# A change to a kernel

A Trainium2 kernel in raw Bass. Each change is traced through the code before it is run; then its result is given, and at the end why.

## The inputs

From the reference program:

~~~python
kernel_name = 'mk_decoder_preln_d2_seqx_r4_6f22cf'
~~~

The reference program's inputs, by name, type and shape:

~~~text
x: float32 [2, 512, 512]
ctx_2048: float32 [2, 1024, 512]
L0_attn_W_in: float32 [2048, 512]
L0_attn_conv_w: float32 [1024, 1024]
L0_attn_W_x: float32 [160, 1024]
L0_attn_W_dt: float32 [1024, 128]
L0_attn_b_dt: float32 [1024]
L0_attn_D: float32 [1024]
L0_attn_W_out: float32 [512, 1024]
L0_xattn_wq: float32 [512, 512]
L0_xattn_bq: float32 [512]
L0_xattn_wkv: float32 [1024, 512]
L0_xattn_bkv: float32 [1024]
L0_xattn_wp: float32 [512, 512]
L0_xattn_bp: float32 [512]
L0_ffn_sw1: float32 [256, 512]
L0_ffn_swg: float32 [256, 512]
L0_ffn_sw2: float32 [512, 256]
L0_ffn_rw1: float32 [16, 256, 128]
L0_ffn_rwg: float32 [16, 256, 128]
L0_ffn_rw2: float32 [16, 128, 256]
L0_ffn_Wg: float32 [16, 512]
L0_ffn_Wdown: float32 [128, 512]
L0_ffn_Wup: float32 [512, 128]
L0_ffn_biases: float32 [16]
L1_attn_qkv_w: float32 [6144, 512]
L1_attn_out_w: float32 [512, 2048]
L1_attn_gate_w: float32 [2048, 512]
L1_attn_norm_w: float32 [2048]
L1_xattn_Wq: float32 [512, 512]
L1_xattn_Wg: float32 [512, 512]
L1_xattn_bg: float32 [512]
L1_xattn_Wkv: float32 [1024, 512]
L1_xattn_Wo: float32 [512, 512]
L1_ffn_gate_w: float32 [2048, 512]
L1_ffn_up_w: float32 [2048, 512]
L1_ffn_down_w: float32 [512, 2048]
~~~

## The kernel

This version passes the check below. Parts that the changes do not touch are left out, as marked.

~~~python
import numpy as np
import concourse.bass as bass
from concourse import mybir
F32 = mybir.dt.float32
BF16 = mybir.dt.bfloat16
U32 = mybir.dt.uint32
F32R = mybir.dt.float32r
ALU = mybir.AluOpType
ACT = mybir.ActivationFunctionType
AX = mybir.AxisListType
P = 128
TOK, DM = 1024, 512
TT, KD = TOK // P, DM // P
BANK = 512
# ... lines 15 to 30 left out
class Core:
    def __init__(self, nc, dram, out):
# ... lines 33 to 39 left out
        self.stats = self.at("stats", [P, TT, 6], F32, 48.75)
# ... lines 41 to 45 left out
        self.ps = nc.alloc_psum_tensor("ps", [P, 8, BANK], F32)
        self.w_rows = nc.dram_tensor("w_rows", (16, TOK), F32, kind="Internal").ap()
        self.f_rows = nc.dram_tensor("f_rows", (len(FJOBS), P, KD, BANK), F32, kind="Internal").ap()
    def at(self, name, shape, dt, kb):
        off = self.base + int(kb * 1024)
        return self.nc.alloc_sbuf_tensor_at(name, shape, dt, offset=off)
    def sem(self, name):
        s = self.nc.alloc_semaphore(name)
        self.stage_sems.append(s)
# ... lines 55 to 78 left out
def layernorm_dve(c, tag, aggr_done, rstd_done, normed):
    nc, dve = c.nc, c.nc.vector
    stats_done = c.sem(f"{tag}_stats_done")
    for t in range(TT):
        nc.vector.bn_stats(c.stats[:, t, :], c.x[:, t, :]).then_inc(stats_done, 1)
    for t in range(TT):
        dve.wait_ge(stats_done, t + 1)
        nc.vector.bn_aggr(c.mv[:, t, :], c.stats[:, t, :]).then_inc(aggr_done, 1)
# ... lines 87 to 89 left out
    for t in range(TT):
        nc.vector.tensor_scalar(c.xn[:, t, :], c.x[:, t, :], c.mv[:, t, 0:1], c.rstd[:, t:t + 1],
                                ALU.subtract, ALU.mult).then_inc(normed, 1)
class TileNorm:
    def __init__(self, c, tag):
        self.c = c
        self.stats_done, self.aggr_done, self.var_done, self.rstd_done, self.normed = (
            c.sem(f"{tag}_{n}") for n in ("stats_done", "aggr_done", "var_done", "rstd_done", "normed"))
    def measure_dve(self, dve, t):
        c, nc = self.c, self.c.nc
        nc.vector.bn_stats(c.stats[:, t, :], c.x[:, t, :]).then_inc(self.stats_done, 1)
        dve.wait_ge(self.stats_done, t + 1)
        nc.vector.bn_aggr(c.mv[:, t, :], c.stats[:, t, :]).then_inc(self.aggr_done, 1)
# ... lines 103 to 109 left out
    def scale_by_blocks(self, dve, t):
        c, nc = self.c, self.c.nc
        dve.wait_ge(self.rstd_done, t + 1)
        nc.vector.tensor_scalar(by_blocks(c.xn[:, t, :]), in_order(c.x[:, t, :]), c.mv[:, t, 0:1], c.rstd[:, t:t + 1],
                                ALU.subtract, ALU.mult).then_inc(self.normed, 1)
    def scale_dve(self, dve, t):
        c, nc = self.c, self.c.nc
        dve.wait_ge(self.rstd_done, t + 1)
        nc.vector.tensor_scalar(c.xn[:, t, :], c.x[:, t, :], c.mv[:, t, 0:1], c.rstd[:, t:t + 1],
                                ALU.subtract, ALU.mult).then_inc(self.normed, 1)
def norm_and_transpose(c, tag, extra_pe=None, extra_act=None):
    nc = c.nc
    normed, turned = c.sem(f"{tag}_normed"), c.sem(f"{tag}_turned")
    moved_act, moved_dve = c.sem(f"{tag}_moved_act"), c.sem(f"{tag}_moved_dve")
    aggr_done, rstd_done = c.sem(f"{tag}_aggr_done"), c.sem(f"{tag}_rstd_done")
    with nc.Block() as block:
# ... lines 126 to 129 left out
        def _(dve):
            layernorm_dve(c, tag, aggr_done, rstd_done, normed)
# ... lines 132 to 144 left out
        def _(pe):
            for t in range(TT):
                pe.wait_ge(normed, t + 1)
# ... lines 148 to 150 left out
def norm_and_split(c, tag, high, low):
    aggr_done, rstd_done, normed = c.sem(f"{tag}_aggr_done"), c.sem(f"{tag}_rstd_done"), c.sem(f"{tag}_normed")
    turn_and_split(c, tag, high, low, (aggr_done, rstd_done, normed))
# ... lines 154 to 213 left out
def mixer(c):
# ... lines 215 to 239 left out
    normed, aggr_done, rstd_done = c.sem("a_normed"), c.sem("a_aggr_done"), c.sem("a_rstd_done")
# ... lines 241 to 249 left out
    with nc.Block() as block:
# ... lines 251 to 275 left out
        def _(act):
# ... lines 277 to 279 left out
            for j in range(2 * KD):
# ... lines 281 to 283 left out
                if 4 <= j < 6:
                    half = slice((j - 4) * BANK, (j - 3) * BANK)
                    act.wait_ge(in_z, 16)
                    nc.scalar.activation(winz_parts[0][:, :, half], winzT[:, :, half], ACT.Copy).then_inc(wz_high, 1)
# ... lines 288 to 293 left out
        def _(dve):
            for i, (_, src, dst) in enumerate(SPLITS):
# ... lines 296 to 299 left out
            layernorm_dve(c, "a", aggr_done, rstd_done, normed)
            for j in range(2 * KD):
# ... lines 302 to 305 left out
                if 4 <= j < 6:
                    half = slice((j - 4) * BANK, (j - 3) * BANK)
                    dve.wait_ge(wz_high, j - 3)
                    nc.vector.tensor_tensor(winz_parts[1][:, :, half], winzT[:, :, half],
                                            winz_parts[0][:, :, half].bitcast(F32), ALU.subtract).then_inc(wz_low, 1)
# ... lines 311 to 315 left out
    JOBS = [(n, m) for n in range(HALVES) for m in range(KI)]
# ... lines 317 to 326 left out
    with nc.Block() as block:
# ... lines 328 to 346 left out
        def _(pe):
            for j, (n, m) in enumerate(JOBS):
# ... lines 349 to 374 left out
        def _(act):
# ... lines 376 to 381 left out
            for j, (n, m) in enumerate(JOBS):
# ... lines 383 to 399 left out
        def _(dve):
            dve.wait_ge(in_d, 16)
            for j, (n, m) in enumerate(JOBS):
# ... lines 403 to 420 left out
                if n == 1 and 2 <= m < 4:
                    for t in range(2 * m - 4, 2 * m - 2):
                        dve.wait_ge(norm.normed, t + 1)
# ... lines 424 to 473 left out
class TokenNorm:
    def __init__(self, c, tag):
        self.c = c
        self.stats_done, self.aggr_done, self.var_done, self.rstd_done, self.normed = (
            c.sem(f"{tag}_{n}") for n in ("stats_done", "aggr_done", "var_done", "rstd_done", "normed"))
        self.measured = self.groups = self.rooted = 0
    def measure_dve(self, dve, t):
        c, nc = self.c, self.c.nc
        self.measured += 1
        nc.vector.bn_stats(c.stats[:, t, :], c.x[:, t, :]).then_inc(self.stats_done, 1)
        dve.wait_ge(self.stats_done, self.measured)
        nc.vector.bn_aggr(c.mv[:, t, :], c.stats[:, t, :]).then_inc(self.aggr_done, 1)
# ... lines 486 to 494 left out
    def scale_dve(self, dve, t, group):
        c = self.c
        dve.wait_ge(self.rstd_done, group)
        c.nc.vector.tensor_scalar(c.xn[:, t, :], c.x[:, t, :], c.mv[:, t, 0:1], c.rstd[:, t:t + 1],
                                  ALU.subtract, ALU.mult).then_inc(self.normed, 1)
class AttentionStart:
    def __init__(self, c):
        self.wkT = c.at("b_wkT", [P, KD, DM], F32, 52)
        self.ctxT = c.at("b_ctxT_first", [P, 2, KD, CHUNK], F32, 60)
        self.wvT = c.at("b_wvT", [P, KD, DM], F32, 68)
        self.wk_parts = [c.at("b_wk_high", [P, KD, DM], F32R, 132), c.at("b_wk_low", [P, KD, DM], F32R, 140)]
        self.wv_parts = [c.at("b_wv_high", [P, KD, DM], F32R, 180), c.at("b_wv_low", [P, KD, DM], F32R, 188)]
        self.ctx_parts = [c.at("b_ctx_high_first", [P, 2, KD, CHUNK], F32R, 16),
                          c.at("b_ctx_low_first", [P, 2, KD, CHUNK], F32R, 24)]
        self.bv = c.at("b_bv", [P, DM], F32, 196)
        self.bq = c.at("b_bq", [P, KD], F32, 50.0625)
        self.bk = c.at("b_bk", [P, KD], F32, 50.125)
        self.sx = c.at("b_sx", [P, TT], F32, 50.1875)
        self.sx_inv = c.at("b_sx_inv", [P, TT], F32, 50.5)
def cross_attention(c):
    nc, start = c.nc, c.start
    H, DH, KEYS = 16, 32, 1024
    KT = KEYS // P
    KF = c.at("b_KF", [P, KD, CTX], F32, 52)
    V = c.at("b_V", [P, CTX // P, H, DH], F32, 84)
    wk_parts, wv_parts, bv, bq, bk, sx = start.wk_parts, start.wv_parts, start.bv, start.bq, start.bk, start.sx
    wq = c.at("b_wq", [P, KD, DM], F32, 100)
    wp = c.at("b_wp", [P, KD, DM], F32, 108)
    wqT = c.at("b_wqT", [P, KD, DM], BF16, 116)
    wq_int = c.at("b_wq_int", [P, KD, DM], BF16, 120)
    wp_int = c.at("b_wp_int", [P, KD, DM], BF16, 124)
    sx_row = c.at("b_sx_row", [P, TOK], F32, 128)
    xq = c.at("b_xq", [P, TT, DM], BF16, 148)
    xqF = c.at("b_xqF", [P, KD, TOK], BF16, 156)
    q_raw = c.at("b_q_raw", [P, 2, BANK], F32, 164)
    ctxT = c.at("b_ctxT", [P, 2, KD, CHUNK], F32, 168)
    ctx_parts = [c.at("b_ctx_high", [P, 2, KD, CHUNK], F32R, 32), c.at("b_ctx_low", [P, 2, KD, CHUNK], F32R, 40)]
    qF = c.at("b_qF", [P, KD, TOK], F32, 16)
    o = c.at("b_o", [P, TT, DM], F32, 32)
    bp = c.at("b_bp", [P, DM], F32, 46)
    kS = [c.at(f"b_kS{i}", [P, 4, KEYS], F32R, kb) for i, kb in enumerate((116, 132))]
    qS = [c.at(f"b_qS{i}", [P, 4, BANK], F32R, kb) for i, kb in enumerate((148, 168))]
# ... lines 537 to 543 stand in the diff
    nm_parts = c.at("b_nm_parts", [16, 2, 2, P], F32R, 204.75)
    nm = c.at("b_nm", [P, 2, 16], F32, 206.75)
    oinv = c.at("b_oinv", [P, 2, 4, 2], F32, 206.875)
    mark = c.at("b_mark", [1, 1], F32, 206.9375)
    last_max = c.at("b_last_max", [P, TT // 2], F32, 207)
    so_inv = c.at("b_so_inv", [P, TT], F32, 207.0625)
    oq = c.at("b_oq", [P, TT, DM], BF16, 84)
    oqF = c.at("b_oqF", [P, KD, TOK], BF16, 92)
    tmp = [c.at("b_tmp", [P, 2, DM], F32, 76), c.at("b_tmp_late", [P, 2, DM], F32, 128)]
    swq = c.at("b_swq", [P, KD], F32, 50.25)
    swp = c.at("b_swp", [P, KD], F32, 50.3125)
    so = c.at("b_so", [P, TT], F32, 50.375)
    NC = CTX // CHUNK
    PER = CHUNK // P
    in_wq, in_wp, in_bp = c.sem("b_in_wq"), c.sem("b_in_wp"), c.sem("b_in_bp")
    in_ctx = [c.sem(f"b_in_ctx{slot}") for slot in range(2)]
    ctx_high, ctx_low = c.sem("b_ctx_high"), c.sem("b_ctx_low")
    k_done, k_moved, v_done, v_moved = (c.sem(f"b_{n}") for n in ("k_done", "k_moved", "v_done", "v_moved"))
    x_max, x_scaled, x_rounded, x_int = (c.sem(f"b_{n}") for n in ("x_max", "x_scaled", "x_rounded", "x_int"))
    wq_ready, wp_ready = c.sem("b_wq_ready"), c.sem("b_wp_ready")
    turned, turned_act, turned_dve = c.sem("b_turned"), c.sem("b_turned_act"), c.sem("b_turned_dve")
    spread, spread_moved = c.sem("b_spread"), c.sem("b_spread_moved")
    scales_ready = c.sem("b_scales_ready")
    q_done, q_scaled, q_ready = c.sem("b_q_done"), c.sem("b_q_scaled"), c.sem("b_q_ready")
    first_norm = TokenNorm(c, "b_ln")
    SOURCES = ([(xq, xqF, t) for t in range(TT)] + [(wq_int, wqT, m) for m in range(KD)]
               + [(wp_int, wpT, m) for m in range(KD)])
    X_TURNS = TT + KD
    def turn_target(j):
        _, dst, m = SOURCES[j]
        return dst[:, :, m * P:(m + 1) * P]
    def turned_bank(j):
        return c.ps[:, j % 4, 0:BANK // 2].bitcast(BF16).rearrange("p (k t) -> p k t", k=KD)
    def context_parts(n):
        return [x[:, n % 2] for x in (start.ctx_parts if n < 2 else ctx_parts)]
    GROUPS = [(b, f) for b in range(2) for f in range(KD)]
    NG, QT = len(GROUPS), BANK // P
    UNITS = 4 * QT
    PAIRS = 2 * NG
# ... lines 583 to 589 stand in the diff
    split_done, split_low, v_ready = c.sem("b_split_done"), c.sem("b_split_low"), c.sem("b_v_ready")
    job_done, job_read = c.sem("b_job_done"), c.sem("b_job_read")
    nm_split, ones_set, vones_set = (c.sem(f"b_{n}") for n in ("nm_split", "ones_set", "vones_set"))
    st_done, exp_done, av_done = (c.sem(f"b_{n}") for n in ("st_done", "exp_done", "av_done"))
    o_moved, inv_done = c.sem("b_o_moved"), c.sem("b_inv_done")
    SLOTS = 2 * TURNS_PER * 2
    LEAD, TURN_AT = 6, 11
    JOBS, JOBS_AT = [("max", 0, u) for u in range(UNITS)] + [("turn", 0, 0)], []
# ... lines 598 to 626 stand in the diff
    o_max, o_scaled, o_rounded = c.sem("b_o_max"), c.sem("b_o_scaled"), c.sem("b_o_rounded")
    added, stats_done, aggr_done, var_done, rstd_done, normed = (
        c.sem(f"c_ln_{n}") for n in ("added", "stats_done", "aggr_done", "var_done", "rstd_done", "normed"))
    oturned, oturned_moved, out_done, out_scaled, xturned, x_moved = (
        c.sem(f"b_{n}") for n in ("oturned", "oturned_moved", "out_done", "out_scaled", "xturned", "x_moved"))
    def token_rows(t):
        return slice(t * P, (t + 1) * P)
    def as_bf16(bank):
        return c.ps[:, bank, 0:BANK // 2].bitcast(BF16).rearrange("p (k t) -> p k t", k=KD)
# ... lines 636 to 641 stand in the diff
            sp.dma_start(kS[s_][place * DH:(place + 1) * DH, h, :].bitcast(F32),
                         k_parts[rows, part, :].bitcast(F32)).then_inc(in_st[s_][h], 16)
        for place, part in enumerate((0, 1, 0)):
            sp.dma_start(qS[s_][place * DH:(place + 1) * DH, h, :].bitcast(F32),
                         q_parts[rows, part, :].bitcast(F32)).then_inc(in_st[s_][h], 16)
    def maxima_rows(sp, g):
        s_ = g % 2
        sp.wait_ge(nm_split, 2 * (g + 1))
        for part in range(2):
            for h in range(4):
                sp.dma_start(qS[s_][96 + part:97 + part, h, :].bitcast(F32),
                             nm_parts[h * QT:(h + 1) * QT, s_, part, :].bitcast(F32)).then_inc(in_rows[s_], 16)
    def maximum_pe(pe, j):
        _, g, u = JOBS[j]
        h, t, s_, banks = u // QT, u % QT, g % 2, 2 * (j % 2)
        if t == 0:
            pe.wait_ge(in_st[s_][h], 96 * (g // 2 + 1))
        for n in range(2):
            last = nc.tensor.matmul(c.ps[:, banks + n, :], qS[s_][0:96, h, t * P:(t + 1) * P],
                                    kS[s_][0:96, h, n * BANK:(n + 1) * BANK], start=True, stop=True)
        return last
    def turn_maxima_pe(pe, j):
        _, g, _ = JOBS[j]
        pe.wait_ge(job_read, JOBS.index(("max", g, UNITS - 1)) + 1)
        return nc.tensor.transpose(c.ps[0:16, 2 * (j % 2), 0:P], nm[:, g % 2, :], c.ident[:])
    def maximum_dve(j):
        _, g, u = JOBS[j]
        banks = 2 * (j % 2)
        nc.vector.tensor_reduce(nm[:, g % 2, u:u + 1], c.ps[:, banks:banks + 2, :], AX.XY, ALU.max,
                                negate=True).then_inc(job_read, 1)
    def turn_maxima_dve(dve, j):
        _, g, _ = JOBS[j]
        moved = c.ps[0:16, 2 * (j % 2), 0:P]
        if g >= 2:
            dve.wait_ge(in_rows[g % 2], 128 * (g // 2))
# ... lines 677 to 682 left out
    def split_group(pool, g, part):
# ... lines 684 to 689 left out
        if part < 2:
            nc.gpsimd.tensor_copy(parts[:, 0, :], src).then_inc(split_done, 1)
        else:
            pool.wait_ge(split_done, 2 + 4 * (g - 1) + part - 1)
            nc.gpsimd.tensor_tensor(parts[:, 1, :], src, parts[:, 0, :].bitcast(F32), ALU.subtract).then_inc(split_done, 1)
    QJOBS = 2 * KD
    FIRST_AT = {n: list(range(lo, hi)) for n, lo, hi in ((4, 0, 2), (5, 2, 8), (6, 8, 14), (7, 14, 17))}
    with nc.Block() as block:
        @block.sync
        def _(sp):
# ... lines 700 to 711 left out
            sp.wait_ge(split_done, 2)
# ... lines 713 to 722 left out
        def _(pe):
# ... lines 724 to 788 left out
            for n in range(4, NC):
                units = [(keys, m) for m in range(KD)] + [(values, i) for i in range(PER)]
                jobs = list(FIRST_AT[n])
                for at, (product, i) in enumerate(units):
# ... lines 793 to 796 left out
        def _(act):
# ... lines 798 to 810 left out
            def move_turned(first, last):
                for j in range(first, last, 2):
# ... lines 813 to 833 left out
            nc.scalar.activation(k_parts[:, 0, :], KF[:, 0, 0:KEYS], ACT.Copy).then_inc(split_done, 1)
            nc.scalar.activation(q_parts[:, 0, :], qF[:, 0, 0:BANK], ACT.Copy).then_inc(split_done, 1)
# ... lines 836 to 845 left out
        def _(dve):
# ... lines 847 to 858 left out
            def move_turned(first, last):
                for j in range(first + 1, last, 2):
# ... lines 861 to 870 left out
            for t in range(4, TT):
                if t == TT - 1:
                    first_norm.scale_dve(dve, t, 1)
                    dve.wait_ge(first_norm.normed, 1)
# ... lines 875 to 910 left out
            dve.wait_ge(split_done, 1)
            nc.vector.tensor_tensor(k_parts[:, 1, :], KF[:, 0, 0:KEYS], k_parts[:, 0, :].bitcast(F32), ALU.subtract).then_inc(split_low, 1)
            dve.wait_ge(split_done, 2)
# ... lines 914 to 916 left out
            nc.vector.memset(VS[:], 1.0).then_inc(vones_set, 1)
            dve.wait_ge(q_ready, QJOBS)
            nc.vector.memset(kS[0][96:98, :, :].bitcast(F32), 1.0).then_inc(ones_set, 1)
            for n in range(4, NC):
                jobs = list(FIRST_AT[n])
                units = [(None, m) for m in range(KD)] + [(move_value, i) for i in range(PER)]
                for at, (move, i) in enumerate(units):
# ... lines 924 to 929 left out
    with nc.Block() as block:
        @block.gpsimd
        def _(pool):
            def values(q):
# ... lines 934 to 936 left out
                if q >= 2:
                    pool.wait_ge(av_done, KT * (q - 1))
                for hh in range(2):
                    nc.gpsimd.tensor_copy(VS[:, 2 * (q % 2) + hh, 0:KT * VW].rearrange("p (k d) -> p k d", k=KT)[:, :, 0:DH],
                                          V[:, b * KT:(b + 1) * KT, 4 * f + 2 * (q % 2) + hh, :]).then_inc(v_ready, 1)
            values(0)
            for g in range(NG):
                values(2 * g + 1)
                if g + 2 < NG:
                    for part in range(4):
                        split_group(pool, g + 2, part)
                if g == 6:
                    pool.wait_ge(var_done, 1)
                    nc.gpsimd.tensor_tensor(c.rstd[:, 0:4], c.var_eps[:, 0:4], c.neg_half[:, 0:4], ALU.pow).then_inc(rstd_done, 1)
                if g + 1 < NG:
                    values(2 * g + 2)
            for t in range(4, TT):
                pool.wait_ge(var_done, t - 2)
                nc.gpsimd.tensor_tensor(c.rstd[:, t:t + 1], c.var_eps[:, t:t + 1], c.neg_half[:, t:t + 1],
                                        ALU.pow).then_inc(rstd_done, 1)
            for i in range(2):
                head.low_down(pool, i)
        @block.sync
        def _(sp):
            def stack(g, h):
                sp.wait_ge(split_done, 2 + 4 * g)
                if g >= 2:
                    sp.wait_ge(st_done, TILES * (g - 2) + 2 * KT * (h // 2 + 1))
                split_rows(sp, g, h)
            sp.dma_start(bp[:], c.dram["b_bp"].partition_broadcast(P)).then_inc(in_bp, 16)
            for g in range(NG):
                for h in range(2):
                    if g + 1 < NG:
                        stack(g + 1, h)
                if g >= 1:
                    maxima_rows(sp, g)
                for h in range(2, 4):
                    if g + 1 < NG:
                        stack(g + 1, h)
                if g == 5:
                    head.load_shared(sp)
            sp.wait_ge(st_done, NT)
            head.load_down(sp)
            head.load_up(sp, 0)
            sp.wait_ge(av_done, KT * PAIRS)
            head.load_up(sp, 1)
            head.store_routes(sp)
            sp.wait_ge(head.r2_low, 2)
        @block.tensor
        def _(pe):
            def turn_output(t, bank):
                pe.wait_ge(o_rounded, 2 * (t + 1))
                for k in range(KD):
                    last = nc.tensor.transpose(as_bf16(bank)[:, k, :], oq[:, t, k * P:(k + 1) * P], c.identb[:])
                return last
            def project_output(t, bank):
                for k in range(KD):
                    last = nc.tensor.matmul(c.ps[:, bank, :], oqF[:, k, token_rows(t)], wpT[:, k, :],
                                            start=k == 0, stop=k == KD - 1)
                return last
            def turn_x(t, bank):
                pe.wait_ge(normed, t + 1)
                for k in range(KD):
                    last = nc.tensor.transpose(c.ps[:, bank, k * P:(k + 1) * P], c.xn[:, t, k * P:(k + 1) * P], c.ident[:])
                return last
            def job(j):
                kind, g, u = JOBS[j]
                banks = 2 * (j % 2)
                if j >= 2:
                    pe.wait_ge(job_read, j - 1)
                if kind == "max":
                    last = maximum_pe(pe, j)
                elif kind == "turn":
                    last = turn_maxima_pe(pe, j)
                elif kind == "spread":
                    for m in range(KD):
                        last = nc.tensor.matmul(c.ps[:, banks, m * P:(m + 1) * P],
                                                swp[:, m:m + 1].to_broadcast([P, P]), c.ident[:], start=True, stop=True)
                elif kind == "oturn":
                    last = turn_output(g, banks)
                elif kind == "oproj":
                    pe.wait_ge(job_read, JOBS.index(("oturn", g, 0)) + 1)
                    last = project_output(g, banks)
                elif kind == "xturn":
                    last = turn_x(g, banks)
                else:
                    pe.wait_ge(o_moved, g + 1)
                    for t in range(QT):
                        last = nc.tensor.transpose(c.ps[:, banks, t * P:(t + 1) * P], oT[:, t * P:(t + 1) * P], c.ident[:])
                last.then_inc(job_done, 1)
            def scores(n):
                q, k, hh = tile_of(n)
                g, h = q // 2, 2 * (q % 2) + hh
                if n % TILES == 0:
                    pe.wait_ge(in_rows[g % 2], 128 * (g // 2 + 1))
                if g == 1 and n % TILES == 0:
                    pe.wait_ge(ones_set, 2)
                if n >= BANKS:
                    pe.wait_ge(exp_done, n - BANKS + 1)
                nc.tensor.matmul(c.ps[:, 4 + n % BANKS, :], kS[g % 2][0:98, h, k * P:(k + 1) * P], qS[g % 2][0:98, h, :],
                                 start=True, stop=True).then_inc(st_done, 1)
            def weigh(n):
                q, k, _ = tile_of(n)
                if k == 0:
                    pe.wait_ge(v_ready, 2 * (q + 1))
                    if q >= 1:
                        pe.wait_ge(o_moved, q)
# ... lines 1044 to 1063 stand in the diff
                pe.wait_ge(oturned_moved, t - 3)
                project_output(t, t - 4).then_inc(out_done, 1)
            def late_turn_x(t):
                turn_x(t, t - 4).then_inc(xturned, 1)
            pe.wait_ge(exp_done, NT)
            pe.wait_ge(job_read, JOBS.index(("xturn", 3, 0)) + 1)
            head.logits(pe, 0)
            job(LAST_PAIR)
            head.logits(pe, 1)
            pe.wait_ge(o_moved, PAIRS)
            head.latent(pe, 0)
            late_turn_output(4)
            head.shared(pe, 0, "sg")
            for t in range(5, TT):
                late_turn_output(t)
            late_project_output(4)
            head.shared(pe, 0, "s1")
            for t in range(5, TT):
                late_project_output(t)
            late_turn_x(4)
            head.shared(pe, 1, "sg")
            late_turn_x(5)
            head.shared(pe, 1, "s1")
            late_turn_x(6)
            for t in (2, 3):
                head.logits(pe, t)
            late_turn_x(7)
            pe.wait_ge(x_moved, 2)
            for t in (4, 5):
                head.logits(pe, t)
            pe.wait_ge(x_moved, 4)
            for t in (6, 7):
                head.logits(pe, t)
            head.latent(pe, 1)
            head.shared(pe, 2, "sg")
            head.shared(pe, 2, "s1")
            head.shared(pe, 3, "sg")
            head.turn_routes(pe)
            head.shared(pe, 3, "s1")
        @block.scalar
        def _(act):
            def move_result(q):
                act.wait_ge(av_done, KT * (q + 1))
                if q >= 1:
                    act.wait_ge(job_done, JOBS.index(("pair", q - 1, 0)) + 1)
                nc.scalar.activation(oT[:], c.ps[:, 7, :], ACT.Copy).then_inc(o_moved, 1)
            for n in range(NT):
# ... lines 1111 to 1118 stand in the diff
                act.wait_ge(oturned, t - 3)
                nc.scalar.activation(oqF[:, :, token_rows(t)], as_bf16(t - 4), ACT.Copy).then_inc(oturned_moved, 1)
            def late_move_x(t):
                act.wait_ge(xturned, t - 3)
                nc.scalar.activation(c.xF[:, :, token_rows(t)], c.ps[:, t - 4, :].rearrange("p (k t) -> p k t", k=KD),
                                     ACT.Copy).then_inc(x_moved, 1)
            head.high_latent(act, 0)
            late_move_output(4)
            head.square_gate(act, 0)
            for t in range(5, TT):
                late_move_output(t)
            head.high_down(act, 0)
            late_move_x(4)
            head.square_gate(act, 1)
            late_move_x(5)
            late_move_x(6)
            late_move_x(7)
            head.high_down(act, 1)
            act.wait_ge(out_done, 4)
            head.high_weights(act, 0)
            head.probabilities(act)
            head.high_latent(act, 1)
            head.high_weights(act, 1)
            head.square_gate(act, 2)
            head.high_weights(act, 2)
            head.square_gate(act, 3)
            head.move_routes(act)
            head.high_weights(act, 3)
        @block.vector
        def _(dve):
            def four(half):
                return slice(4 * half, 4 * half + 4)
            def scales(half):
                dve.wait_ge(o_max, 4 + 6 * half)
                nc.vector.tensor_scalar(so[:, four(half)], so[:, four(half)], 1.0 / 127.0, 1e-8, ALU.mult,
                                        ALU.max).then_inc(o_scaled, 1)
                dve.wait_ge(o_scaled, 2 * half + 1)
                nc.vector.reciprocal(so_inv[:, four(half)], so[:, four(half)]).then_inc(o_scaled, 1)
            def rounded(t):
# ... lines 1158 to 1165 left out
            def residual(t):
                dve.wait_ge(biased, TT)
                nc.vector.tensor_tensor(c.x[:, t, :], c.x[:, t, :], tmp[t // 4][:, t % 2, :], ALU.add).then_inc(added, 1)
            def stats(t):
                dve.wait_ge(added, t + 1)
                nc.vector.bn_stats(c.stats[:, t, :], c.x[:, t, :]).then_inc(stats_done, 1)
                dve.wait_ge(stats_done, t + 1)
                nc.vector.bn_aggr(c.mv[:, t, :], c.stats[:, t, :]).then_inc(aggr_done, 1)
            def variance(tiles):
                dve.wait_ge(aggr_done, tiles.stop)
                nc.vector.tensor_scalar(c.var_eps[:, tiles], c.mv[:, tiles, 1], 1e-5, None, ALU.add).then_inc(var_done, 1)
            def scale_x(t):
                dve.wait_ge(rstd_done, max(1, t - 2))
                nc.vector.tensor_scalar(c.xn[:, t, :], c.x[:, t, :], c.mv[:, t, 0:1], c.rstd[:, t:t + 1],
                                        ALU.subtract, ALU.mult).then_inc(normed, 1)
            def step(kind, t):
                if kind == "maxima":
                    dve.wait_ge(job_read, JOBS.index(("pair", 7, 0)) + 1)
                    nc.vector.tensor_reduce(so[:, t:t + 1], o[:, t, :], AX.X, ALU.max, apply_absolute_value=True).then_inc(o_max, 1)
                elif kind == "scales":
                    scales(0)
                elif kind == "rounded":
                    dve.wait_ge(v_ready, 16)
                    rounded(t)
                elif kind == "residual":
                    dve.wait_ge(job_read, JOBS.index(("oproj", t, 0)) + 1)
                    residual(t)
                elif kind == "stats":
                    stats(t)
                elif kind == "variance":
                    variance(four(0))
                elif kind == "normed":
# ... lines 1198 to 1205 left out
            def job(j):
                kind, g, u = JOBS[j]
                banks = 2 * (j % 2)
                dve.wait_ge(job_done, j + 1)
                if kind == "max":
                    maximum_dve(j)
                elif kind == "turn":
                    turn_maxima_dve(dve, j)
                elif kind == "spread":
                    nc.vector.tensor_copy(swp_row[:], c.ps[:, banks, :]).then_inc(job_read, 1)
                elif kind == "oturn":
                    nc.vector.tensor_copy(oqF[:, :, token_rows(g)], as_bf16(banks)).then_inc(job_read, 1)
                elif kind == "oproj":
                    scale_output(g, banks).then_inc(job_read, 1)
                elif kind == "xturn":
                    nc.vector.tensor_copy(c.xF[:, :, token_rows(g)],
                                          c.ps[:, banks, :].rearrange("p (k t) -> p k t", k=KD)).then_inc(job_read, 1)
                else:
                    b, f = GROUPS[g // 2]
                    acc = c.ps[:, banks, :].rearrange("p (t h d) -> p t h d", t=QT, h=2)
                    nc.vector.reciprocal(oinv[:, g % 2, :, :], acc[:, :, :, DH]).then_inc(inv_done, 1)
                    dve.wait_ge(inv_done, g + 1)
                    col = (4 * f + 2 * (g % 2)) * DH
                    nc.vector.tensor_tensor(o[:, QT * b:QT * (b + 1), col:col + 2 * DH].rearrange("p t (h d) -> p t h d", h=2),
                                            acc[:, :, :, 0:DH],
                                            oinv[:, g % 2, :, :].unsqueeze(3).to_broadcast([P, QT, 2, DH]),
                                            ALU.mult).then_inc(job_read, 1)
            nc.vector.memset(kS[1][96:98, :, :].bitcast(F32), 1.0).then_inc(ones_set, 1)
            for slot, here in enumerate(JOBS_AT):
                for j in here:
                    job(j)
                if slot in STEPS_AT:
                    step(*STEPS_AT[slot])
# ... lines 1239 to 1242 left out
            scales(1)
            for t in range(4, TT):
                rounded(t)
            def late_output(t):
# ... lines 1247 to 1249 left out
                residual(t)
                stats(t)
                variance(slice(t, t + 1))
# ... lines 1253 to 1262 left out
class ExpertsHead:
    E, LAT, HID, SCALE = 16, 128, 256, 2.5
    KH = HID // P
    def __init__(self, c):
        self.c = c
        E, LAT, HID, KH = self.E, self.LAT, self.HID, self.KH
# ... lines 1269 to 1284 left out
        self.prob = c.at("c_prob", [P, TT, E], F32, 156)
# ... lines 1286 to 1292 left out
        self.w_row = [c.at(f"c_w_row{i}", [P, TOK], F32, kb) for i, kb in enumerate((52, 56))]
# ... lines 1294 to 1302 left out
        half = E // 2
        self.jobs = [(n, m) for n in range(2) for m in range(KH)]
        self.splits = [(loaded, w[:, h * half:(h + 1) * half], [p_[:, h * half:(h + 1) * half] for p_ in parts])
# ... lines 1306 to 1389 left out
    def probabilities(self, act):
        c = self.c
        act.wait_ge(self.logit_done, TT)
        c.nc.scalar.activation(self.prob[:].rearrange("p t e -> p (t e)"), c.ps[:, 6, 0:TT * self.E],
# ... lines 1394 to 1411 left out
    def route(self, dve):
        nc, E, step = self.c.nc, self.E, self.step
        prob, sel, rest, top, total, w = self.prob, self.sel, self.rest, self.top, self.total, self.w
# ... lines 1415 to 1420 left out
        chained(nc.vector.tensor_tensor(sel[:], prob[:], self.bias[:].unsqueeze(1).to_broadcast([P, TT, E]), ALU.add))
# ... lines 1422 to 1429 left out
        chained(nc.vector.tensor_tensor(sel[:], sel[:], prob[:], ALU.mult))
# ... lines 1431 to 1438 left out
def experts(c):
    nc, head = c.nc, c.head
    c.stage_sems.append(head.w_stored)
    E, LAT, KH = head.E, head.LAT, head.KH
# ... lines 1443 to 1447 left out
    h = [c.at(f"c_h{i}", [P, BANK], F32, kb) for i, kb in enumerate((128, 130, 176, 178))]
# ... lines 1449 to 1457 left out
    with nc.Block() as block:
# ... lines 1459 to 1510 left out
        def _(pool):
            for j, (e, n, m) in enumerate(UP):
# ... lines 1513 to 1517 left out
        def _(dve):
# ... lines 1519 to 1523 left out
            for j, (e, n, m) in enumerate(UP):
# ... lines 1525 to 1542 left out
def linear_attention(c):
    nc = c.nc
    H, D = 32, 64
    PAIRS, GP = H // 2, 4
    G, CH = PAIRS // GP, TT // 2
    F = H * D
    at = 52.0
    def take(name, shape, dt, kb):
        nonlocal at
        at += kb
        return c.at(f"d_{name}", shape, dt, at - kb)
# ... lines 1554 to 1593 left out
    f_step, f_scaled, f_ratio, f_rounded, f_rows = (c.sem(f"d_f_{n}") for n in ("step", "scaled", "ratio", "rounded", "rows"))
# ... lines 1595 to 1615 left out
    def pair_weights(sp, p):
        for i, name in enumerate(("d_wq", "d_wk", "d_wg")):
# ... lines 1618 to 1646 left out
    with nc.Block() as block:
# ... lines 1648 to 1697 left out
        def _(pe):
            def turn_x(t):
                pe.wait_ge(norm.normed, t + 1)
# ... lines 1701 to 1726 left out
            def queries_keys(p, first, last):
                for i in range(first, last):
# ... lines 1729 to 1744 left out
            def products(p, b):
# ... lines 1746 to 1750 left out
                for ch in range(CH):
                    tok = slice((b * CH + ch) * P, (b * CH + ch + 1) * P)
                    for hh in range(2):
                        rows = slice(hh * D, (hh + 1) * D)
                        last = nc.tensor.matmul(c.ps[:, 2 + (j + hh) % 2, ch * P:(ch + 1) * P], kF[rows, tok], qF[rows, tok],
# ... lines 1756 to 1776 left out
            def outputs(p):
# ... lines 1778 to 1780 left out
                for b in range(2):
                    if p >= 1:
                        pe.wait_ge(ga_done, 2 * (p - 1) + b + 1)
                    for ch in range(CH):
                        t = b * CH + ch
                        col = slice(ch * P, (ch + 1) * P)
                        if ch > 0:
                            for hh in range(2):
                                nc.tensor.matmul(c.ps[hh * D:(hh + 1) * D, 6 + b, col], S[:, ch - 1, b, hh * D:(hh + 1) * D],
                                                 qD[:, t * P:(t + 1) * P], start=True, stop=False, skip_group_check=True)
                        for hh in range(2):
                            h = p % GP * 2 + hh
                            last = nc.tensor.matmul(c.ps[hh * D:(hh + 1) * D, 6 + b, col], v[:, t, h * D:(h + 1) * D],
                                                    A[:, b, hh, ch, :], start=ch == 0, stop=True, skip_group_check=True)
# ... lines 1795 to 1845 left out
        def _(act):
            def pair(p, first=0, last=6):
                j = first_job(p)
                for i in range(first, last):
# ... lines 1850 to 1931 left out
            for i, (loaded, count, raw, parts) in enumerate(c_splits):
                act.wait_ge(loaded, count)
                if i == 2:
                    for slot in range(FSLOTS):
                        act.wait_ge(stored_f[slot], 16 * (FUNITS // FSLOTS))
# ... lines 1937 to 1961 left out
        def _(dve):
# ... lines 1963 to 1993 left out
            def mask_products(p, b):
                dve.wait_ge(in_g[p % 3], 32 * (p // 3 + 1))
                for hh in range(2):
                    j = a_jobs(p) + 2 * b + hh
# ... lines 1998 to 2000 left out
                    nc.vector.tensor_tensor(A[:, b, hh, :, :], c.ps[:, 2 + j % 2, :].rearrange("p (c i) -> p c i", i=P),
                                            mask[:, p % 3, hh, :].unsqueeze(1).to_broadcast([P, CH, P]),
# ... lines 2003 to 2012 left out
            def states(p):
# ... lines 2014 to 2016 left out
                for ch in range(CH - 1):
                    for hh in range(2):
                        rows, cols = slice(hh * D, (hh + 1) * D), slice(hh * D, (hh + 1) * D)
                        new = c.ps[rows, 4:6, ch * P + hh * D:ch * P + (hh + 1) * D]
# ... lines 2021 to 2025 left out
                        if hh == 0:
# ... lines 2027 to 2143 left out
def gated_cross_attention(c):
# ... lines 2145 to 2153 left out
    in_ctx = [c.sem(f"e_in_ctx{slot}") for slot in range(2)]
# ... lines 2155 to 2159 left out
    normed, aggr_done, rstd_done = c.sem("e_normed"), c.sem("e_aggr_done"), c.sem("e_rstd_done")
    with nc.Block() as block:
# ... lines 2162 to 2197 left out
        def _(act):
# ... lines 2199 to 2202 left out
            for j in range(ST):
# ... lines 2204 to 2208 left out
                nc.scalar.activation(ex[:, j % 2, :], ex[:, j % 2, :], ACT.Exp, scale=-1.0).then_inc(k_exp, 1)
# ... lines 2210 to 2221 left out
        def _(dve):
# ... lines 2223 to 2235 left out
            for j in range(ST):
                if j >= TILES and j % TILES == 0 and j // TILES + 1 < NC:
                    low_context(j // TILES + 1)
                if j == TILES:
                    layernorm_dve(c, "e", aggr_done, rstd_done, normed)
# ... lines 2241 to 2248 left out
def mx_scales(c, step, steps, scaled, src, scale, inv, n):
    dve = vector = c.nc.vector
    srcs, scales, invs = mx_parts(src, n), mx_parts(scale, n), mx_parts(inv, n)
    first = steps[0]
    for i in range(n):
        vector.tensor_reduce(scales[i], srcs[i].rearrange("p (b m) -> p b m", m=MX), AX.X, ALU.max,
                             apply_absolute_value=True).then_inc(step, 1)
    for i in range(n):
        dve.wait_ge(step, first + i + 1)
        vector.tensor_scalar(scales[i], scales[i], 1.0 / 448.0, 1e-30, ALU.mult, ALU.max).then_inc(step, 1)
    for i in range(n):
        dve.wait_ge(step, first + n + i + 1)
        vector.reciprocal(invs[i], scales[i]).then_inc(scaled, 1)
    steps[0] += 2 * n
def mx_round(c, step, steps, rounded, src, aux, n):
    dve = vector = c.nc.vector
    srcs, auxs = mx_parts(src, n), mx_parts(aux, n)
    first = steps[0]
    for i in range(n):
        vector.tensor_scalar(auxs[i].bitcast(U32), srcs[i].bitcast(U32), 0x7F800000, None, ALU.bitwise_and).then_inc(step, 1)
    for i in range(n):
        dve.wait_ge(step, first + i + 1)
        vector.tensor_scalar(auxs[i], auxs[i], FP8_SMALL, FP8_ROUND, ALU.max, ALU.mult).then_inc(step, 1)
    for i in range(n):
        dve.wait_ge(step, first + n + i + 1)
        vector.tensor_tensor(srcs[i], srcs[i], auxs[i], ALU.add).then_inc(step, 1)
    for i in range(n):
        dve.wait_ge(step, first + 2 * n + i + 1)
        vector.tensor_tensor(srcs[i], srcs[i], auxs[i], ALU.subtract).then_inc(rounded, 1)
# ... lines 2278 to 2281 left out
def mx_feed_forward(c):
# ... lines 2283 to 2286 left out
    def parts(name, shape, kb, size):
        return [c.at(f"f_{name}_high", shape, F32R, kb), c.at(f"f_{name}_low", shape, F32R, kb + size)]
# ... lines 2289 to 2291 left out
    raw = [c.at(f"f_{name}_turned", [P, 2, KD, BANK], F32, kb) for name, kb in (("gT", 68), ("uT", 100), ("dT", 132))]
# ... lines 2293 to 2301 left out
    def w_turns(s):
# ... lines 2303 to 2307 left out
        first = 0 if n == 0 else 2 * (t % 2)
        return [KD * j + first + i for i in range(count)] if 3 * n + 2 <= j < len(FJOBS) else []
# ... lines 2310 to 2329 left out
    TURN_AT = {e: i for i, e in enumerate(TURNS)}
# ... lines 2331 to 2333 left out
    step, scaled, ratio, rounded, quantised = (c.sem(f"f_{n}") for n in ("step", "scaled", "ratio", "rounded", "quantised"))
# ... lines 2335 to 2351 left out
    JOBS = [(n, m) for n in range(2) for m in range(KD)]
# ... lines 2353 to 2379 left out
    with nc.Block() as block:
# ... lines 2381 to 2393 left out
        def _(pool):
# ... lines 2395 to 2397 left out
            def products(u):
                pool.wait_ge(rounded, 2 * (u + 1))
# ... lines 2400 to 2417 left out
        def _(dve):
# ... lines 2419 to 2436 left out
            def unit_scales(u):
                if u >= XU:
                    dve.wait_ge(h_done, 2 * (u - XU) + 2)
                else:
                    dve.wait_ge(norm.normed, 2 * u + 2)
# ... lines 2442 to 2447 left out
            def unit_round(u):
                dve.wait_ge(ratio, u + 1)
                if u >= 1:
                    dve.wait_ge(rounded, 2 * u)
                mx_round(c, step, steps, rounded, unit_rows(u), aux[:], 2)
                if u < XU:
                    dve.wait_ge(rounded, 2 * (u + 1))
# ... lines 2455 to 2479 left out
            for j, (n, m) in enumerate(JOBS):
# ... lines 2481 to 2488 left out
            for j, (b, m) in enumerate(JOBS):
# ... lines 2490 to 2543 left out
        def _(pe):
# ... lines 2545 to 2588 left out
            for j, (n, m) in enumerate(JOBS):
# ... lines 2590 to 2601 left out
            for j, (n, m) in enumerate(JOBS):
# ... lines 2603 to 2650 left out
        def _(act):
# ... lines 2652 to 2667 left out
            for j in range(NJ):
# ... lines 2669 to 2673 left out
                nc.scalar.activation(e.ex[:, j % 2, :], e.ex[:, j % 2, :], ACT.Exp, scale=-1.0).then_inc(q_exp, 1)
            for j, (n, m) in enumerate(JOBS):
# ... lines 2676 to 2763 left out
~~~

## The check

Each version is built for the chip and then run in the instruction-level simulator with its race detector on. The run must end, and the outputs must be finite and agree with the reference within bounds. A version can fail by a data race, a semaphore race, a deadlock, NaN or inf, wrong values, a read of memory that it has not written, or a refusal by the build. The simulator fills memory that was never written with NaN and refuses most reads of bytes that still belong to an earlier tile.

## Change 1, to the kernel above

~~~diff
--- before.py
+++ after.py
@@ -537,7 +537,7 @@
     k_parts = c.at("b_k_parts", [P, 2, KEYS], F32R, 156)
     q_parts = c.at("b_q_parts", [P, 2, BANK], F32R, 164)
     wpT = c.at("b_wpT", [P, KD, DM], BF16, 176)
-    pr = c.at("b_pr", [P, 8, BANK], F32, 180)
+    pr = [c.at("b_pr0", [P, 8, BANK], F32, 180), c.at("b_pr1", [P, 8, BANK], F32, 100)]
     swp_row = c.at("b_swp_row", [P, DM], F32, 196)
     oT = c.at("b_oT", [P, BANK], F32, 198)
     VS = c.at("b_VS", [P, 4, KT * (DH + 1) + DH], F32, 200)
@@ -583,7 +583,8 @@
     TILES, NT = 4 * KT, 4 * KT * NG
     TURNS_PER = 2 * KT // 4
     NSS = PAIRS * TURNS_PER
-    RING, BANKS = 8, 3
+    RING, BANKS = 16, 3
+    JOINED = 2
     VW, VPAD = DH + 1, 2 * DH
     in_st = [[c.sem(f"b_in_st{i}{h}") for h in range(4)] for i in range(2)]
     in_rows = [c.sem(f"b_in_rows{i}") for i in range(2)]
@@ -598,29 +599,29 @@
     FIRST_JOBS = len(JOBS)
     def first_slot(g, u):
         return SLOTS * (g - 1) - LEAD + u if g > 1 else 3 + 10 * u // UNITS
-    for slot in range(2 * NSS + 5):
+    for slot in range(2 * NSS + 9):
         g, here = slot // SLOTS, len(JOBS)
         JOBS += [("max", gg, u) for gg in range(1, NG) for u in range(UNITS) if first_slot(gg, u) == slot]
-        q = (slot - 3) // (2 * TURNS_PER) - 1
-        if slot == 2 * (TURNS_PER * (q + 1) + 1) + 1 and 0 <= q < PAIRS:
+        q = (slot - 7) // (2 * TURNS_PER) - 1
+        if slot == 2 * (TURNS_PER * (q + 1) + 3) + 1 and 0 <= q < PAIRS:
             JOBS.append(("pair", q, 0))
         if g + 1 < NG and slot % SLOTS == (TURN_AT if g else 13):
             JOBS.append(("turn", g + 1, 0))
         if slot == 20:
             JOBS.append(("spread", 0, 0))
-        if g == 4 and 11 <= slot % SLOTS < 15:
-            JOBS.append(("oturn", slot % SLOTS - 11, 0))
-        if slot in range(4 * SLOTS + 14, 4 * SLOTS + 22, 2):
-            JOBS.append(("oproj", (slot - 4 * SLOTS - 14) // 2, 0))
-        if g == 6 and 5 <= slot % SLOTS < 9:
-            JOBS.append(("xturn", slot % SLOTS - 5, 0))
+        if slot in range(4 * SLOTS + 15, 4 * SLOTS + 19):
+            JOBS.append(("oturn", slot - 4 * SLOTS - 15, 0))
+        if slot in range(4 * SLOTS + 18, 4 * SLOTS + 26, 2):
+            JOBS.append(("oproj", (slot - 4 * SLOTS - 18) // 2, 0))
+        if g == 6 and 9 <= slot % SLOTS < 13:
+            JOBS.append(("xturn", slot % SLOTS - 9, 0))
         JOBS_AT.append(range(here, len(JOBS)))
     LAST_PAIR = len(JOBS) - 1
     STEPS_AT = {4 * SLOTS + at: step for at, step in
-                [(4 + t, ("maxima", t)) for t in range(4)] + [(8, ("scales", 0))] + [(9 + t, ("rounded", t)) for t in range(4)]
-                + [(15 + 2 * t, ("residual", t)) for t in range(4)] + [(23 + t, ("stats", t)) for t in range(4)]
-                + [(27, ("variance", 0))] + [(34 + t, ("normed", t)) for t in range(4)]
-                + [(60 + t, ("most", 4 + t)) for t in range(4)]
+                [(8 + t, ("maxima", t)) for t in range(4)] + [(12, ("scales", 0))] + [(13 + t, ("rounded", t)) for t in range(4)]
+                + [(19 + 2 * t, ("residual", t)) for t in range(4)] + [(27 + t, ("stats", t)) for t in range(4)]
+                + [(31, ("variance", 0))] + [(38 + t, ("normed", t)) for t in range(4)]
+                + [(64 + t, ("most", 4 + t)) for t in range(4)]
                 + [(24 + 2 * t - 4 * SLOTS, ("bias", t)) for t in range(TT)]}
     head = c.head = ExpertsHead(c)
     biased = c.sem("b_biased")
@@ -636,6 +637,8 @@
     def tile_of(n):
         ss, i = n // 4, n % 4
         return ss // TURNS_PER, 2 * (ss % TURNS_PER) + i // 2, i % 2
+    def prob(slot):
+        return pr[slot // 8][:, slot % 8, :]
     def split_rows(sp, g, h):
         s_, rows = g % 2, slice(h * DH, (h + 1) * DH)
         for place, part in enumerate((0, 0, 1)):
@@ -1044,20 +1047,21 @@
                 pe.wait_ge(exp_done, n + 2)
                 for hh in range(2):
                     last = nc.tensor.matmul(c.ps[2 * DH * hh:2 * DH * (hh + 1), 7, :],
-                                            VS[:, 2 * (q % 2) + hh, k * VW:k * VW + VPAD], pr[:, (n + hh) % RING, :],
+                                            VS[:, 2 * (q % 2) + hh, k * VW:k * VW + VPAD], prob((n + hh) % RING),
                                             start=k == 0, stop=k == KT - 1)
                 last.then_inc(av_done, 1)
             pe.wait_ge(ones_set, 1)
-            for ss in range(NSS + 1):
-                for half in range(2):
-                    if ss < NSS:
-                        scores(4 * ss + 2 * half)
-                        scores(4 * ss + 2 * half + 1)
-                    for j in JOBS_AT[2 * ss + half]:
-                        job(j)
-                if ss >= 1:
-                    weigh(4 * (ss - 1))
-                    weigh(4 * (ss - 1) + 2)
+            for first in range(0, NSS + JOINED, JOINED):
+                for ss in range(first, first + JOINED):
+                    for half in range(2):
+                        if ss < NSS:
+                            scores(4 * ss + 2 * half)
+                            scores(4 * ss + 2 * half + 1)
+                        for j in JOBS_AT[2 * ss + half]:
+                            job(j)
+                if first >= JOINED:
+                    for n in range(4 * (first - JOINED), 4 * first, 2):
+                        weigh(n)
             def late_turn_output(t):
                 turn_output(t, t - 4).then_inc(oturned, 1)
             def late_project_output(t):
@@ -1111,8 +1115,8 @@
                 act.wait_ge(st_done, n + 1)
                 if n >= RING:
                     act.wait_ge(av_done, (n - RING) // 2 + 1)
-                nc.scalar.activation(pr[:, n % RING, :], c.ps[:, 4 + n % BANKS, :], ACT.Exp).then_inc(exp_done, 1)
-                if n >= 2 * KT and n % (2 * KT) == 3:
+                nc.scalar.activation(prob(n % RING), c.ps[:, 4 + n % BANKS, :], ACT.Exp).then_inc(exp_done, 1)
+                if n >= 2 * KT and n % (2 * KT) == 7:
                     move_result(n // (2 * KT) - 1)
             move_result(PAIRS - 1)
             def late_move_output(t):
~~~

### Trace

1. The diff, hunk by hunk.
- `pr` becomes two F32 buffers of 8 slots: `b_pr0` at 180 KiB and `b_pr1` at 100 KiB.
- `RING` goes 8 to 16, and `JOINED = 2` is new.
- `JOBS_AT` covers `2 * NSS + 9` slots. Pair, oturn, oproj and xturn jobs and the group-4 steps move 4 slots later.
- `prob(slot)` picks the half of the ring.
- PE runs two `ss` of scores and then four `weigh` calls. It touches bank 7, banks 4 to 6, `av_done` and `exp_done`.
- ACT writes `prob(n % RING)`, and `move_result` fires at `n % 16 == 7`.

2. Constants. `TILES, NT = 4 * KT, 4 * KT * NG` with KT = 8 and NG = 8 gives 32 and 256. TURNS_PER = 4, PAIRS = 16, NSS = 64, SLOTS = 16. CTX and CHUNK are defined in left-out lines. `ctxT` [P, 2, KD, CHUNK] F32 spans 60 to 68 before `wvT`, which gives CHUNK = 256. `FIRST_AT` has chunks 4, 5, 6 and 7, so NC = 8 and CTX = 2048. `values` agrees: it reads tiles `b * KT:(b + 1) * KT` with b up to 1, so V holds at least 16 key tiles.

3. Does the new schedule deadlock? First trip, `first = 0`: scores 0 to 7, no weigh. Score 7 needs `exp_done` 5, and exp 0 to 7 wait on no slot. `first = 2`: scores 8 to 15, then weigh 0, 2, 4, 6, so `av_done` = 4. `first = 4`: scores 16 to 23; exp 23 needs `(23 - 16) // 2 + 1` = 4, already met. Weigh 8 to 14 then bring `av_done` to 8.

4. After exp 23, `move_result(0)` waits for `av_done` 8. Weigh 14 needs `exp_done` 16, which is past, so 8 arrives. `first = 6`: scores 24 to 31 need exps up to 29, and exp 29 needs `av_done` 7. Pair 0 sits at slot `2 * (4 + 3) + 1` = 15, in `ss` 7, and waits for `o_moved` 1, given after exp 23. Weigh 16 comes after it with `o_moved` 1 in hand. `move_result(1)` at n = 39 waits for pair 0, already queued by PE. The cycle question closes.

5. The tail. `range(0, 66, 2)` ends at `first = 64`, whose job slots reach 131. Pair 15 sits at `2 * (64 + 3) + 1` = 135, below `len(JOBS_AT)` = 137, and is issued by `job(LAST_PAIR)` after the loop. Pair 14 is at 127, inside. The last weighs are n = 248 to 254. `av_done` ends at 128 = `KT * PAIRS`, as `load_up(sp, 1)` expects.

6. The moved steps. Pair 7 is at slot 71; `maxima` starts at 72 and waits for it. Scales sit at 76, rounded at 77 to 80, oturn at 79 to 82, oproj at 82, 84, 86, 88, and residual at 83, 85, 87, 89. At a shared slot jobs come before the step, and residual t stands after oproj t. Normed is at 102 to 105 and xturn at 105 to 108; jobs at slot 105 come before `("normed", 3)`, but xturn 0 needs only `normed` 1. Each later xturn t at 105 + t has its norm earlier on the DVE queue. These close.

7. Ring bookkeeping. Exp n overwrites the slot of n - 16 after `av_done` `(n - 16) // 2 + 1`, which is the weigh reading tile n - 16 (for even n, tiles n - 16 and n - 15). For n = 24: 5, the weigh of tiles 8 and 9. Reuse inside the ring is guarded. `prob((n + hh) % RING)` with even n stays in one half, and its shape is [P, 512] as before.

8. Who owns the bytes of `b_pr1`? Size per partition: 8 x 512 x 4 = 16384 bytes, so 100 to 116 KiB. `wq` (100 to 108) and `wp` (108 to 116) are named there, and their use belongs to the earlier block. Is anything else live there? `V = c.at("b_V", [P, CTX // P, H, DH], F32, 84)` has 16 x 16 x 32 x 4 = 32768 bytes, spanning 84 to 116. Its first 8 key tiles (b = 0) occupy 84 to 100, its last 8 (b = 1) 100 to 116.

9. Cross-check on liveness. `oq` at 84 and `oqF` at 92, 8 KiB each, fill exactly 84 to 100, and `rounded` waits `v_ready` 16, meaning eight `values` calls, all of b = 0. The b = 0 half is reused only after those reads, and `oq` and `oqF` leave the b = 1 half alone.

10. Reads of the b = 1 half. GROUPS has b = 1 for g = 4 to 7, so `values(8)` to `values(15)` read `V[:, 8:16, ...]`, at 100 to 116 KiB on GpSimd. `values(8)` is called at the end of g = 3 and waits only for `av_done` 56.

11. Writes into the same bytes. ACT exp 8 goes to `prob(8)` = `pr[1][:, 0, :]` at 100 to 102 KiB, during group 0. V tile 8 occupies those same 2 KiB. Exps 9 to 15 cover tiles 9 to 15. The values stored by the previous block for batch 1 are gone before any `values(8)`. No line refills V in this block.

12. Does anything order the two engines near the read? `values(8)` may begin once 56 weigh increments exist. Exp 136 to 143 write `b_pr1` and wait `av_done` 61 to 64, supplied by the weighs of q = 7, which need `v_ready` 16 and not the 18 of `values(8)`. Their scores belong to g = 4, whose splits `split_group(pool, 4, ...)` were issued in g = 2. So neither the read completes before these writes by any wait, nor the writes before the read. Heads 0 and 1 of tile 8 are the first 256 bytes of slot 8, so the addresses truly overlap. The architecture page of the Trainium skill says engines are parallel unless a semaphore stands between them.

13. Other `b_pr1` uses: the head's loads sit at addresses in left-out lines and cannot be checked.

14. Weighing. The schedule, semaphores and ring indices hold. `b_pr1` lies on live V data for batch 1: exps clobber it, which would also give wrong attention outputs. The unordered ACT write and GpSimd read of the same SBUF bytes stand in the wait graph on every schedule and should be reported during the run, before outputs are compared. A data race is the expected first failure, with wrong values behind it.

Verdict before the run: it fails with a data race (chance of passing: 3 in 100).

### Result

The version read memory that it had not written, or went out of bounds.

~~~text
RuntimeError: Attempt to read data for sbuf tensor b_V_1499 (id: 52) accessed memory that's potentially conflicting with
  - b_pr1_1523 (line 51, 
~~~

## Trying a fix

Steps 8, 10 and 11 found it: `b_V_1499` is V, `b_pr1_1523` the new half-ring on its batch-1 tiles, still read by `values(8)`. The message is cut after "line 51,". No printed 16 KiB is surely free, so the joined weighs must fit eight slots.

~~~diff
--- before.py
+++ after.py
@@ -538,5 +538,5 @@
     q_parts = c.at("b_q_parts", [P, 2, BANK], F32R, 164)
     wpT = c.at("b_wpT", [P, KD, DM], BF16, 176)
-    pr = [c.at("b_pr0", [P, 8, BANK], F32, 180), c.at("b_pr1", [P, 8, BANK], F32, 100)]
+    pr = [c.at("b_pr0", [P, 8, BANK], F32, 180)]
     swp_row = c.at("b_swp_row", [P, DM], F32, 196)
     oT = c.at("b_oT", [P, BANK], F32, 198)
@@ -584,5 +584,5 @@
     TURNS_PER = 2 * KT // 4
     NSS = PAIRS * TURNS_PER
-    RING, BANKS = 16, 3
+    RING, BANKS = 8, 3
     JOINED = 2
     VW, VPAD = DH + 1, 2 * DH
@@ -1060,7 +1060,6 @@
                         for j in JOBS_AT[2 * ss + half]:
                             job(j)
-                if first >= JOINED:
-                    for n in range(4 * (first - JOINED), 4 * first, 2):
-                        weigh(n)
+                for n in range(max(0, 4 * first - 2), min(NT, 4 * first + 6), 2):
+                    weigh(n)
             def late_turn_output(t):
                 turn_output(t, t - 4).then_inc(oturned, 1)
~~~

V keeps its bytes, and four weighs stay joined, now trailing the scores by two tiles. Trip `first` needs exp `4 * first + 4`, hence `av_done` `2 * first - 1`, exactly what earlier trips gave. Weigh 16 waits for `o_moved` 1, given after exp 23, which weigh 14 releases. The last trip weighs only 254, so `av_done` ends at 128. The remaining risk is the output jobs moved four slots later, beside left-out head loads. Chance of passing: 77 in 100.

The patched version passed the check.

The run confirms that a ring confined to `b_pr0` passes; it was not run on a chip. The overlap is removed, so the fault is cured. Given up are the 16 slots and most of the lag: weighs trail the scores by two tiles, against eight in change 1 and four before it. "must fit eight slots" is too strong: a lag of four or six tiles needs 10 or 12 slots, so 4 or 8 KiB more. No run tested a hunk alone.

## Why change 1 failed

The deciding rule is in the stated check: most reads of bytes that belong to another tile are refused. Before the change `pr` lay at 180 to 196 KiB only, and no exp wrote into V. `values(8)` waits for `av_done` 56, whose weighs need exps up to 111, so exps 8 to 15 come first on every schedule. A chip would be harmed: the code copies exponentials into VS in place of batch 1 values (not run).

The trace in hindsight. Steps 8 to 11 found the real cause, and their sums hold. Step 14 went wrong: it said the unordered pair "should be reported during the run, before outputs are compared" and put wrong values behind it. It never set the overwrite against the printed rule on foreign bytes.

That overwrite is ordered before the read by `pool.wait_ge(av_done, KT * (q - 1))`, which makes the foreign read certain, while a race depends on later exps.

Step 12 says of exps 136 to 143 that no wait orders them with the read. That agrees with the printed code, but it left out exps 120 to 127, which wait for `av_done` 53 to 56 and which no printed wait orders with the read either. The check did not report a race in this run. The patched version has neither pair, since no probability slot lies in V.

Step 4's "exps up to 29" is a count: score 31 needs `exp_done` 29, the exps 0 to 28.

To carry over. When a buffer grows at a fixed address, add up the bytes of every name there and find the last read of each. If the old name is read after the new name's write, no line refills those bytes through the old name in between, and every such write that has run by then is ordered before the read, expect for most reads the foreign-read refusal before a race between later accesses.
